# Start-up job order, finer transpose waits, and the hand-over into the first expert tile of the cross-attention and MoE kernel

A Trainium2 kernel in raw Bass, reviewed for correctness before it was run.

## The reference

~~~python
import numpy as np
import jax
import jax.numpy as jnp
def _softmax(x, axis=-1):
    return jax.nn.softmax(x, axis=axis)
def _gelu(x):
    return jax.nn.gelu(x, approximate=True)
def _silu(x):
    return jax.nn.silu(x)
def _sigmoid(x):
    return jax.nn.sigmoid(x)
def _layernorm(x, axis=-1, eps=1e-05):
    m = jnp.mean(x, axis=axis, keepdims=True)
    v = jnp.var(x, axis=axis, keepdims=True)
    return (x - m) / jnp.sqrt(v + eps)
def _scatter_add(tgt, idx, src, axis=0):
    return tgt.at[idx].add(src)
def _segment_sum(src, seg, n):
    return jax.ops.segment_sum(src, seg, n)
kernel_name = 'mk_xattn_ffn_d1_seqx_r4_236a9b'
def setup_inputs(seed: int=0):
    np.random.seed(seed)
    _w = jnp.asarray
    def _rec_inputs():
        import jax
        import jax.numpy as jnp
        _rk = jax.random.key(seed)
        x = -0.0002928 + 1 * jax.random.normal(jax.random.fold_in(_rk, 1), (2, 1024, 256), jnp.float32)
        _lenS = 1024 - jax.random.randint(jax.random.fold_in(_rk, 7), (2,), 0, max(1, 1024 // 4) + 1, jnp.int32)
        _lenS2 = 154 - jax.random.randint(jax.random.fold_in(_rk, 8), (2,), 0, max(1, 154 // 4) + 1, jnp.int32)
        _ctx_1024P = jax.random.normal(jax.random.fold_in(_rk, 11), (2, 16, 256), jnp.float32)
        _ctx_1024c = jax.random.dirichlet(jax.random.fold_in(_rk, 511), 0.3 * jnp.ones((16,), jnp.float32), (2, 154))
        _ctx_1024t = jnp.einsum('bsk,bkd->bsd', _ctx_1024c, _ctx_1024P)
        _ctx_1024t = _ctx_1024t * jax.lax.rsqrt(jnp.mean(jnp.square(_ctx_1024t)) + 1e-12) * 0.953939
        ctx_1024 = 0.000227908 + 0.99994 * (_ctx_1024t + 0.3 * jax.random.normal(jax.random.fold_in(_rk, 611), (2, 154, 256), jnp.float32))
        return (x, ctx_1024)
    x, ctx_1024 = _rec_inputs()
    def _L0_xattn_setup():
        import jax, jax.numpy as jnp
        import numpy as np
        HEADS = 16
        key = jax.random.key(seed)
        ks = jax.random.split(key, 6)
        b, n, m, dim = (2, 512, 128, 256)
        s = dim ** (-0.5)
        return {'x': jax.random.normal(ks[0], (b, n, dim), jnp.float32), 'mem': jax.random.normal(ks[1], (b, m, dim), jnp.float32), 'Wq': jax.random.normal(ks[2], (dim, dim), jnp.float32) * s, 'Wkv': jax.random.normal(ks[3], (dim, 2 * dim), jnp.float32) * s, 'Wout': jax.random.normal(ks[4], (dim, dim), jnp.float32) * s, 'bout': jnp.zeros((dim,), jnp.float32)}
    _L0_xattn_all = _L0_xattn_setup()
    _L0_xattn_in = {k: v for k, v in _L0_xattn_all.items() if k in ('Wq', 'Wkv', 'Wout', 'bout')}
    del _L0_xattn_all
    def _L0_ffn_setup():
        import jax, jax.numpy as jnp
        import numpy as np
        key = jax.random.key(seed)
        k0, k1, k2, k3 = jax.random.split(key, 4)
        B, S, D, F, E = (8, 512, 256, 512, 8)
        x = jax.random.normal(k0, (B, S, D), dtype=jnp.float32)
        Wg = jax.random.normal(k1, (D, E), dtype=jnp.float32) * 0.02
        W1 = jax.random.normal(k2, (E, D, F), dtype=jnp.float32) * 0.02
        W2 = jax.random.normal(k3, (E, F, D), dtype=jnp.float32) * 0.02
        return {'x': x, 'Wg': Wg, 'W1': W1, 'W2': W2}
    _L0_ffn_all = _L0_ffn_setup()
    _L0_ffn_in = {k: v for k, v in _L0_ffn_all.items() if k in ('Wg', 'W1', 'W2')}
    del _L0_ffn_all
    return {'x': x, 'ctx_1024': ctx_1024, 'L0_xattn_Wq': _L0_xattn_in['Wq'], 'L0_xattn_Wkv': _L0_xattn_in['Wkv'], 'L0_xattn_Wout': _L0_xattn_in['Wout'], 'L0_xattn_bout': _L0_xattn_in['bout'], 'L0_ffn_Wg': _L0_ffn_in['Wg'], 'L0_ffn_W1': _L0_ffn_in['W1'], 'L0_ffn_W2': _L0_ffn_in['W2']}
def reference(x, ctx_1024, L0_xattn_Wq, L0_xattn_Wkv, L0_xattn_Wout, L0_xattn_bout, L0_ffn_Wg, L0_ffn_W1, L0_ffn_W2):
    import jax
    import jax.numpy as jnp
    def _L0_xattn_ref(x, mem, Wq, Wkv, Wout, bout):
        import jax, jax.numpy as jnp
        import numpy as np
        HEADS = 16
        b, n, dim = x.shape
        h = HEADS
        d = dim // h
        scale = d ** (-0.5)
        mem_len = mem.shape[1]
        q = x @ Wq
        xc = jnp.concatenate((mem, x), axis=1)
        kv = xc @ Wkv
        k, v = jnp.split(kv, 2, axis=-1)
        def to_heads(t):
            bb, nn, _ = t.shape
            return t.reshape(bb, nn, h, d).transpose(0, 2, 1, 3)
        q, k, v = (to_heads(q), to_heads(k), to_heads(v))
        dots = jnp.einsum('bhid,bhjd->bhij', q, k) * scale
        j = dots.shape[-1]
        i_idx = jnp.arange(n)[:, None]
        j_idx = jnp.arange(j)[None, :]
        mask = j_idx > i_idx + mem_len
        dots = jnp.where(mask[None, None], -jnp.inf, dots)
        attn = jax.nn.softmax(dots, axis=-1)
        out = jnp.einsum('bhij,bhjd->bhid', attn, v)
        out = out.transpose(0, 2, 1, 3).reshape(b, n, dim)
        return out @ Wout + bout
    def _L0_ffn_ref(x, Wg, W1, W2):
        import jax, jax.numpy as jnp
        import numpy as np
        B, S, D = x.shape
        E = Wg.shape[1]
        T = B * S
        cap = max(1, T // E)
        xt = x.reshape(T, D)
        logits = xt @ Wg
        probs = jax.nn.softmax(logits, axis=-1)
        pT = probs.T
        _, top_idx = jax.lax.top_k(pT, cap)
        sel = jnp.zeros((E, T), dtype=bool).at[jnp.arange(E)[:, None], top_idx].set(True)
        masked = jnp.where(sel, pT, -jnp.inf)
        assigned = sel.any(axis=0)
        tok2exp = jnp.where(assigned, jnp.argmax(masked, axis=0), jnp.argmax(pT, axis=0))
        weights = jnp.take_along_axis(probs, tok2exp[:, None], axis=1)[:, 0]
        out = jnp.zeros_like(xt)
        for e in range(E):
            gate = jnp.where(tok2exp == e, weights, 0.0)
            h = jax.nn.gelu(xt @ W1[e], approximate=False) @ W2[e]
            out = out + gate[:, None] * h
        return out.reshape(B, S, D)
    x = x + _L0_xattn_ref(_layernorm(x, axis=-1), ctx_1024, L0_xattn_Wq, L0_xattn_Wkv, L0_xattn_Wout, L0_xattn_bout)
    x = x + _L0_ffn_ref(_layernorm(x, axis=-1), L0_ffn_Wg, L0_ffn_W1, L0_ffn_W2)
    return x
_drawn_inputs = setup_inputs
def setup_inputs(seed=0):
    import zlib
    import numpy as np
    out = dict(_drawn_inputs(seed))
    spreads = {'L0_xattn_bout': (0.0, 0.1)}
    factors = {'L0_ffn_Wg': 4.095, 'L0_ffn_W1': 3.907, 'L0_ffn_W2': 3.83}
    for name, (base, spread) in spreads.items():
        noise = np.random.default_rng([zlib.crc32(name.encode()), seed]).standard_normal(out[name].shape)
        drawn = base * np.exp(spread * noise) if base else spread * noise
        out[name] = jnp.asarray(drawn.astype(out[name].dtype))
    for name, factor in factors.items():
        out[name] = (out[name] * factor).astype(out[name].dtype)
    return out
~~~

## The kernel before

This version passed the check below.

Parts that the change does not touch are left out, as marked.

~~~python
from contextlib import ExitStack
import concourse.bass as bass
from concourse import mybir
F32 = mybir.dt.float32
BF16 = mybir.dt.bfloat16
I32 = mybir.dt.int32
U32 = mybir.dt.uint32
U16 = mybir.dt.uint16
ALU = mybir.AluOpType
ACT = mybir.ActivationFunctionType
AX = mybir.AxisListType
P = 128
NB = 2
S = 1024
M = 154
D = 256
KT = D // P
H = 16
HD = D // H
NG = 4
GH = H // NG
J = M + S
JT = -(-J // P)
JP = JT * P
QT = S // P
T = NB * S
TT = T // P
E = 8
F = 512
FT = F // P
CAP = T // E
NS = (T + E * (P - 1)) // P + 1
SCALE = float(HD) ** -0.5
EPS = 1e-5
NPROD = 6
STAGE_CUT = 3
QPART = [0, 0, 1, 1, 0, 2]
KPART = [0, 1, 0, 1, 2, 0]
NPIECES = 10
NREM = 3
NSQ = 6
SCALE_CUTS = 4
XW = 2 * D
RING = 4
XRING = 6
NST = 3
NS = -(-NS // RING) * RING
NS_MOST = (T // P + E // 2) // RING * RING
RUN = 4
KROWS = NPROD * HD
SROWS = KROWS + 2
VC = 32
SAFE = 70.0
NEG = -1.0e30
def first_query(t):
    return max(0, t * P - M)
STEP_TILES = [[0], [5, 6], [4, 7], [3, 8, 9], [1], [2]]
assert sorted(sum(STEP_TILES, [])) == list(range(JT))
STEPS = []
# ... lines 60 to 66 left out
NSTEP = len(STEPS)
# ... lines 68 to 75 left out
NPIECE = sum(len(max_pieces(qt)) for qt in range(QT))
# ... lines 77 to 87 left out
VALUE_PIECES = [halves(sorted(((t, a, z, c0 - q0) for (t, q0, c0) in step for (a, z) in split_at_bank(q0, S)),
# ... lines 89 to 91 left out
LAST = NB * NG - 1
SHORT = JT - 1
SHORT_KEYS = J - SHORT * P
assert SHORT_KEYS <= 32 and GH == 4 and any(len(tiles) > 1 and tiles[-1] == SHORT for tiles in STEP_TILES)
NARROW = STEP_TILES.index([1])
def xattn_ffn(nc, x, ctx, Wq, Wkv, Wout, bout, Wg, W1, W2, out, rows_d, qd, kd, sums_d, recs_d, force_shift=False):
    es = ExitStack()
    with es:
        def sb(name, shape, dt=F32):
            return es.enter_context(nc.sbuf_tensor(name, shape, dt))
        def sem(name):
            return es.enter_context(nc.semaphore(name))
# ... lines 104 to 109 left out
        VN = NB * JT * D
        v_all = wts[:, E * KT * F + E * FT * D - VN:].rearrange("p (b t n) -> p b t n", b=NB, t=JT)
        E_EARLY = (E * FT * D - VN) // (FT * D)
# ... lines 113 to 193 left out
        ps = es.enter_context(nc.psum_tensor("ps", [P, 4096], F32))
# ... lines 195 to 226 left out
        pad_done = sem("pad_done")
        tr_done = sem("tr_done")
        proj_ready = sem("proj_ready")
        hi_done = sem("hi_done")
# ... lines 231 to 302 left out
        gate_there = sem("gate_there")
        gate_v_done = sem("gate_v_done")
        gates_ready = sem("gates_ready")
        texp_done = sem("texp_done")
        tile_made = sem("tile_made")
        slots_ready = sem("slots_ready")
        idx_done = sem("idx_done")
        index_there = sem("index_there")
        first_done = sem("first_done")
        first_in = sem("first_in")
        fx_ready = sem("fx_ready")
        fx_done = sem("fx_done")
        fh_ready = sem("fh_ready")
        fg_done = sem("fg_done")
        fw_done = sem("fw_done")
        fv_done = sem("fv_done")
        fy_first = sem("fy_first")
        y_first = sem("y_first")
        fy_ready = sem("fy_ready")
        fy_done = sem("fy_done")
        def jobs_of(b):
            q = [[("q", b, m, n0, 512) for n0 in range(0, S, 512)] for m in range(KT)]
            k = [[("k", b, m, a, z - a) for (a, z) in ((0, M), (M, M + 512), (M + 512, J))] for m in range(KT)]
            v = [("v", b, t) for t in range(0, JT, 2)]
            flip = [[("t", b, q4, c) for c in range(KT)] for q4 in range(2)]
            return q, k, v, flip
        q0, k0, v0, flip0 = jobs_of(0)
        q1, k1, v1, flip1 = jobs_of(1)
        JOBS = ([("c", 0), ("c", 1), k0[0][0], k0[1][0]] + flip0[0] + [k1[0][0], k1[1][0],
                q0[0][0], v0[0], k0[0][1], ("s", 0), ("w", 0)] + flip0[1]
                + [v0[1], q0[0][1], k0[0][2], q0[1][0], k0[1][1], v0[2], q0[1][1], ("g", 0), k0[1][2], v0[3]] + flip1[0]
                + [v0[4], ("l", 0), q1[0][0]] + flip1[1]
                + [k1[0][1], ("m", 0), q1[1][0], ("n", 0), q1[0][1], k1[1][1], k1[0][2], v1[0], ("o", 0), q1[1][1], ("l", 1),
                   k1[1][2], v1[1], ("m", 1), v1[2], v1[3], v1[4], ("n", 1), ("o", 1)])
        NBK = 8
        def job_bank(jn):
            return bank((jn - len(JOBS)) % NBK)
        def flipped(b, end):
            q4s = min(end - M - 1, S - 1) // 512 + 1 if end > M else 0
            return 1 + max(i for i, jn in enumerate(TR) if JOBS[jn][1] == b and (JOBS[jn][0] == "c" or JOBS[jn][2] < q4s))
        QK = [n for n, j in enumerate(JOBS) if j[0] in "qk"]
        TR = [n for n, j in enumerate(JOBS) if j[0] in "tc"]
        def pieces_until(b, m):
            return 1 + max(i for i, jn in enumerate(QK) if JOBS[jn][1] == b and JOBS[jn][2] <= m)
        VJ = [n for n, j in enumerate(JOBS) if j[0] == "v"]
        PER_HALF = 5
        PER_B = PER_HALF * KT
        def n2_col(i):
            kind, b, m, n0, w = JOBS[QK[i]]
            return b * PER_B + m * PER_HALF + (n0 // 512 if kind == "q" else S // 512 + (n0 + 512 - M) // 512)
        assert sorted(n2_col(i) for i in range(len(QK))) == list(range(len(QK)))
        def stores(slot, n):
            return len([i for i in range(n) if i % NPIECES == slot])
        work_at = [0]
        def work(n):
            a = mid[:, work_at[0]:work_at[0] + n]
            work_at[0] += n
            assert work_at[0] <= NB * NG * S
            return a
        of_tile = work(TT * NS // 2).bitcast(BF16).rearrange("p (t n) -> p t n", t=TT)
        token_v = work(2 * TT * NS // 2).bitcast(BF16).rearrange("p (t c n) -> p t c n", t=TT, c=2)
        gate_v = work(TT * 3 * NS // 2).bitcast(BF16).rearrange("p (t c n) -> p t c n", t=TT, c=3)
        in_tile = [work(RUN * P // 2).bitcast(BF16).rearrange("p (c i) -> p c i", i=RUN) for _ in range(TT // RUN)]
        xT_sb = [work(D) for _ in range(2)]
        hT_sb = [work(F) for _ in range(2)]
        y_sb = [work(D) for _ in range(RING)]
        first_x = y_sb[RING - 1]
        xs_sb = [work(XW) for _ in range(XRING)]
        WTILES = list(range(QT)) + [12, 13, 14, 15, 8, 9, 10, 11]
        WBANK = [0, 1, 2, 3, 1, 7, 2, 3] + [1, 7, 2, 3] * 2
        BACK = [0, 6]
        HC = GH * HD
# ... lines 375 to 377 left out
        TE = TT * E
        route = [[v_st[i][:, :, :, :].rearrange("p t h c -> p (t h c)"), 0] for i in range(2)]
        route.append([flat[:, 2 * QT * D:2 * QT * D + JT * GH * VC], 0])
        def rwork(i, n):
            buf, at = route[i]
            route[i][1] += n
            assert route[i][1] <= JT * GH * VC
            return buf[:, at:at + n]
        r_probs = rwork(0, TE)
        r_keep = rwork(0, TE)
# ... lines 388 to 429 left out
        LOW = 14
        WEIGHTS = [[float(1 << sh) for sh in range(14, -1, -2)], [float(1 << sh) / (2 << LOW) for sh in range(LOW - 2, -1, -2)]]
        UPPER = len(WEIGHTS[0])
        ROUNDS = UPPER + len(WEIGHTS[1])
        r_cmp = [flat[:, FT * D * 6 + i * P:FT * D * 6 + (i + 1) * P] for i in range(2 * UPPER)]
        TO_TILES = float(3 << 29)
        APART = 4096.0
# ... lines 437 to 454 left out
        def _(sp):
# ... lines 456 to 554 left out
                    second_weights(range(g - 2, g - 1))
            sp.wait_ge(v_in, 2 * NG)
            second_weights(range(E_EARLY, E))
            rd = rows_d.rearrange("(t p) n -> p t n", p=P)
            def rows_away(c, src):
                sp.dma_start(rd[:, 4 * c:4 * c + 4, 0:D], src).then_inc(rows_sent, 16)
                sp.dma_start(rd[:, 4 * c:4 * c + 4, D:2 * D], xres[:, 4 * c:4 * c + 4, :]).then_inc(rows_sent, 16)
            for n, c in enumerate(range(4)):
                sp.wait_ge(xn2s_done, 4 * n + 4)
                rows_away(c, (xn2a if c < 2 else xn2b)[:, 4 * (c % 2):4 * (c % 2) + 4, :])
            sp.wait_ge(texp_done, 2)
            fl = sp.value_load(more[0:1, 0:1], min_val=0, max_val=1)
            for u in range(RING):
                sp.wait_ge(sent[u], 16 * (NS_MOST // RING))
            with sp.If(fl > 0):
                for u in range(RING):
                    sp.wait_ge(sent[u], 16 * (NS // RING))
        @blk.gpsimd
        def _(pool):
            nc.gpsimd.memset(ones_b[:, :], 1.0).then_inc(ones_made, 1)
            nc.gpsimd.memset(zeros_b[:, :], 0.0).then_inc(ones_made, 1)
            nc.gpsimd.memset(mean_f, -1.0 / D).then_inc(mean_made, 1)
            nc.gpsimd.memset(wgc, 0.0).then_inc(mean_made, 1)
            nc.gpsimd.memset(ident[:, :], 0.0).then_inc(ident_made, 1)
            pool.wait_ge(ident_made, 1)
            nc.gpsimd.affine_select(out=ident[:, :], in_=ident[:, :], compare_op=ALU.not_equal, fill=1.0,
                                    base=0, pattern=[[-1, P]], channel_multiplier=1).then_inc(ident_made, 1)
            nc.gpsimd.memset(eps_c[:, :], EPS).then_inc(eps_made, 1)
            nc.gpsimd.iota(icol, pattern=[[1, P]], base=0, channel_multiplier=0).then_inc(iota_made, 1)
            nc.gpsimd.iota(irow[:, :], pattern=[[0, 1]], base=0, channel_multiplier=1).then_inc(iota_made, 1)
# ... lines 585 to 659 left out
            for half in range(2):
                pool.wait_ge(cand_made, 1 + UPPER * half)
                for n, w in enumerate(WEIGHTS[half]):
                    if n + 1 < UPPER:
                        for j in range(1, 3):
# ... lines 665 to 689 left out
            def give(k):
                pool.sem_inc(index_there, 1)
                if k in (NS_MOST - 1, NS - 1):
                    pool.wait_ge(y_first, 1 if k == NS_MOST - 1 else 2)
                pool.wait_ge(fy_done, k + 1 + 2)
                pool.indirect_dma_start(out_rows, bass.IndirectOffsetOnAxis(slot_tok[:, k:k + 1], 0), y_sb[k % RING], None,
                                        bounds_check=token_end, oob_is_err=False).then_inc(sent[k % RING], 16)
            for k in [1, 2, 0] + list(range(3, XRING)):
                take(k)
            for k in range(NS_MOST):
                if k + XRING < NS_MOST:
                    pool.wait_ge(fy_done, k + 1 + 2)
                    take(k + XRING)
                give(k)
            pool.wait_ge(texp_done, 2)
            fl = pool.value_load(more[0:1, 0:1], min_val=0, max_val=1)
            with pool.If(fl > 0):
                for k in range(NS_MOST, NS):
                    take(k)
                for k in range(NS_MOST, NS):
                    give(k)
        @blk.scalar
        def _(act):
            def root(c):
                act.wait_ge(ve_done, c + 1)
                nc.scalar.activation(rstd[:, 4 * c:4 * c + 4], ve[:, 4 * c:4 * c + 4], ACT.Sqrt).then_inc(sqrt_done, 1)
            act.wait_ge(ones_made, 1)
            nc.scalar.activation(warm[:, 0:1], ones_b[0:1, 0:1], ACT.Sqrt)
            act.dma_start(ctx_sb[:, :, 0, :], ctx[:, 0:P, :].rearrange("b p d -> p b d")).then_inc(ctx_in, 16)
            act.dma_start(ctx_sb[0:M - P, :, 1, :], ctx[:, P:M, :].rearrange("b p d -> p b d")).then_inc(ctx_in, 16)
            root(0)
            nqk = nt = 0
            part_due = None
            def square(i):
                w = JOBS[QK[i]][4]
                act.wait_ge(hi_done, i + 1)
                if i >= NSQ:
                    act.wait_ge(norm_done, i - NSQ + 1)
                nc.scalar.activation(sq[:, i % NSQ, 0:w], piece[:, i % NPIECES, 0, 0:w], ACT.Square).then_inc(sq_done, 1)
            for jn, job in enumerate(JOBS):
                if job[0] in "nosgm":
                    continue
                act.wait_ge(proj_ready, jn + 1)
                bk, b = job_bank(jn), job[1]
                if job[0] == "t":
                    q4, k = job[2], job[3]
                    nc.scalar.copy(xcT[:, b, k, M + 512 * q4:M + 512 * q4 + 512], bk).then_inc(tr_done, 1)
                    nt += 1
                    if nt == KT:
                        root(1)
                elif job[0] == "w":
                    nc.scalar.copy(woT, bk.rearrange("p (k n) -> p k n", k=KT)).then_inc(woT_done, 1)
                elif job[0] == "l":
                    nc.scalar.copy(lxT, bk[:, 0:S // 4]).then_inc(lxT_done, 1)
                elif job[0] == "c":
                    nc.scalar.copy(xcT[:, b, :, 0:M], bk[:, 0:KT * M].rearrange("p (k n) -> p k n", k=KT)).then_inc(tr_done, 1)
                elif job[0] == "v":
                    nc.scalar.copy(v_all[:, b, job[2]:job[2] + 2, :], bk.rearrange("p (t n) -> p t n", t=2)).then_inc(vcopy_done, 1)
                else:
                    w, sl = job[4], nqk % NPIECES
                    if nqk >= NPIECES:
                        act.wait_ge(qk_out[sl], 16 * (nqk // NPIECES))
                    nc.scalar.copy(piece[:, sl, 0, 0:w], bk[:, 0:w]).then_inc(hi_done, 1)
                if part_due is not None:
                    square(part_due)
# ... lines 755 to 764 left out
            def exps(g0):
                for s in range(NSTEP):
                    c0 = STEPS[s][0][2]
                    c1 = STEPS[s][-1][2] + S - STEPS[s][-1][1]
                    for r in range(GH):
                        end = c1 - SHORT_KEYS if STEPS[s][-1][0] == SHORT and r < GH - 1 else c1
                        act.wait_ge(st_ready, (g0 * NSTEP + s) * GH + r + 1)
                        if r == 0:
                            act.wait_ge(pv_done, g0 * NSTEP + s + 1)
                        nc.scalar.activation(pbuf[:, s % 2, r, c0:end], st_ps[(s * GH + r) % NST][:, c0:end], ACT.Exp,
                                             scale=SCALE).then_inc(exp_done, 1)
            for g in range(2 * NG):
                exps(g)
            def take_raw(n, half):
# ... lines 779 to 782 left out
                else:
                    act.wait_ge(pv_done, 2 * NG * NSTEP + 2)
                nc.scalar.copy(raw[:, 512 * half:512 * half + 512], o_ps[:, 512 * half:512 * half + 512]).then_inc(last_raw, 1)
            def take_back(n, half):
                act.wait_ge(back_ready, n + 1)
                nc.scalar.copy(pk[GH * HD:P, 1, 1, 512 * half:512 * half + 512],
                               bank(BACK[half])[GH * HD:P, :]).then_inc(back_done, 1)
            def normal(t):
# ... lines 791 to 802 left out
            nc.scalar.activation(r_probs, r_probs, ACT.Exp).then_inc(lexp_done, 1)
            act.sem_inc(fx_done, 2)
            act.sem_inc(fg_done, 2)
            nc.scalar.activation(warm[:, 3:4], ones_b[0:1, 0:1], ACT.Sign)
# ... lines 807 to 827 left out
            act.wait_ge(gate_cut, 4)
            act.wait_ge(selT_read, 1)
            nc.scalar.copy(gate_ps, r_gs).then_inc(gate_there, 1)
            act.wait_ge(texp_done, 2)
            act.wait_ge(w1_in, 16 * E)
            def ffn_w(k):
                e = act.value_load(r_texp[0:1, k:k + 1], min_val=0, max_val=E - 1)
                act.wait_ge(fh_ready, k + 1)
                nc.scalar.copy(w1c_sb[k % 2], w1_sb[:, bass.ds(e * (KT * F), KT * F)]).then_inc(fw_done, 1)
            def ffn_x(k):
                act.wait_ge(fx_ready, k + 1)
                act.wait_ge(fh_ready, k + 1)
                nc.scalar.copy(xT_sb[k % 2], bank(k % 2)[:, 0:D]).then_inc(fx_done, 1)
            def ffn_h(k):
                act.wait_ge(fh_ready, k + 1 + 2)
                act.wait_ge(fy_ready, k + 1)
                nc.scalar.activation(hT_sb[k % 2], bank(2 + k % 2), ACT.Gelu).then_inc(fg_done, 1)
            def tiles(k0, k1):
                ffn_w(k0)
                ffn_x(k0)
                ffn_w(k0 + 1)
                ffn_x(k0 + 1)
                for k in range(k0, k1):
                    ffn_h(k)
                    if k0 < k < k1 - 1:
                        ffn_x(k + 1)
                    if k + 2 < k1:
                        ffn_w(k + 2)
            tiles(0, NS_MOST)
            fl = act.value_load(more[0:1, 0:1], min_val=0, max_val=1)
            with act.If(fl > 0):
                tiles(NS_MOST, NS)
        @blk.tensor
        def _(pe):
# ... lines 862 to 865 left out
            def free_bank(jn):
                if jn in VJ:
                    pe.wait_ge(vcopy_done, VJ.index(jn) + 1)
                elif jn in TR:
                    pe.wait_ge(tr_done, TR.index(jn) + 1)
                elif jn in QK:
                    pe.wait_ge(lo_done, QK.index(jn) + 1)
# ... lines 873 to 881 left out
                    pe.wait_ge(lx_done, JOBS[jn][1] + 1)
                elif JOBS[jn][0] == "n":
                    pe.wait_ge(over_done, JOBS[jn][1] + 1)
                else:
                    pe.wait_ge(flag_done, JOBS[jn][1] + 1)
            def shifted(b):
                pe.wait_ge(flag_done, b + 1)
                return pe.value_load(flag[0:1, b:b + 1], min_val=0, max_val=1)
            def unused(n):
                for _ in range(n):
                    nc.tensor.matmul(job_bank(NBK - 1)[:, 0:P], ones_b[:, :], ones_b[:, :], start=True, stop=True)
            pe.wait_ge(ones_made, 1)
            unused(60)
            for jn, job in enumerate(JOBS[:-2]):
                b, bk = job[1], job_bank(jn)
                if jn == len(JOBS) - 3:
                    fl = shifted(0)
                if jn >= NBK:
                    free_bank(jn - NBK)
                if job[0] == "t":
                    q4, k = job[2], job[3]
                    for i in range(4):
                        pe.wait_ge(xn_done, b * QT + 4 * q4 + i + 1)
                        last = nc.tensor.transpose(bk[:, i * P:(i + 1) * P],
                                                   xn[:, b * QT + 4 * q4 + i, k * P:(k + 1) * P], ident[:, :])
                elif job[0] == "c":
                    pe.wait_ge(ident_made, 2)
                    pe.wait_ge(ctx_in, 32)
                    for k in range(KT):
                        nc.tensor.transpose(bk[:, k * M:k * M + P], ctx_sb[:, b, 0, k * P:(k + 1) * P], ident[:, :])
                        last = nc.tensor.transpose(bk[:, k * M + P:k * M + M],
                                                   ctx_sb[0:M - P, b, 1, k * P:(k + 1) * P], ident[0:M - P, 0:M - P])
                elif job[0] == "v":
                    t = job[2]
                    pe.wait_ge(wv_in, 16)
                    pe.wait_ge(pad_done, 1)
                    pe.wait_ge(tr_done, flipped(b, (t + 2) * P))
                    for i in range(2):
                        for k in range(KT):
# ... lines 921 to 939 left out
                elif job[0] == "l":
                    pe.wait_ge(wgc_done, 1)
                    pe.wait_ge(tr_done, flipped(b, J))
                    for k in range(KT):
                        for c in range(4):
# ... lines 945 to 960 left out
                elif job[0] == "n":
                    pe.wait_ge(heads_made, 1)
                    pe.wait_ge(bound_done, 2 * KT * (b + 1))
                    last = nc.tensor.matmul(bk[:, 0:2 * KT], heads[:, :], bpeak[:, b, :, :].rearrange("p m c -> p (m c)"),
                                            start=True, stop=True)
                elif job[0] == "o":
                    pe.wait_ge(over_done, b + 1)
                    last = nc.tensor.matmul(bk[0:1, 0:1], over[:, b:b + 1], ones_b[:, 0:1], start=True, stop=True)
                else:
                    m, n0, w = job[2:]
                    c0 = n0 + (M if job[0] == "q" else 0)
                    pe.wait_ge(wq_in if job[0] == "q" else wk_in, 16)
                    pe.wait_ge(tr_done, flipped(b, c0 + w))
                    for k in range(KT):
                        w_ap = (wq_sb if job[0] == "q" else wkv_sb)[:, k, m * P:(m + 1) * P]
                        last = nc.tensor.matmul(bk[:, 0:w], w_ap, xcT[:, b, k, c0:c0 + w],
                                                start=(k == 0), stop=(k == KT - 1))
                last.then_inc(proj_ready, 1)
            assert JOBS[-2:] == [("n", 1), ("o", 1)]
            for jn in range(len(JOBS) - NBK, len(JOBS) - NBK + 2):
                free_bank(jn)
            pe.wait_ge(low_done, len(QK))
            pe.wait_ge(ones_rows, 16 * 4)
            def scores(pa, s, r, g0):
                pe.wait_ge(exp_done, (g0 * NSTEP + s) * GH + r + 1)
                for (t, q0, c0) in STEPS[s]:
                    if t == SHORT:
# ... lines 988 to 999 left out
            def values(pa, s, g0, half):
                pieces = VALUE_PIECES[s][half]
                if s == 0:
# ... lines 1003 to 1007 left out
                    pe.wait_ge(exp_done, (g0 * NSTEP + s) * GH + GH + NST)
                elif s == NSTEP - 1 and half == 0:
                    assert all(a >= first_query(t) + P for (t, a, z, dc) in pieces)
                    pe.wait_ge(exp_done, (g0 * NSTEP + s) * GH + GH + NST)
# ... lines 1012 to 1064 left out
            def group(pa, g0, fl, before_g=None):
# ... lines 1066 to 1068 left out
                for s in range(NSTEP):
                    for r in range(NST):
                        if g0 == 0 and s == 0 and r > 0:
                            for jn in range(len(JOBS) - NBK + 2 * r, len(JOBS) - NBK + 2 * r + 2):
                                free_bank(jn)
                        scores(pa, s, r, g0)
                        if g0 == 0 and (s, r) == (0, NST - 1):
                            keep_first(4)
                        if g0 == 0 and (s, r) == (1, 0):
# ... lines 1078 to 1130 left out
            for n in range(8, TT):
# ... lines 1132 to 1134 left out
                wout(n)
            def keep_running(n):
                for _ in range(n):
                    nc.tensor.matmul(bank(4)[:, 0:P], ones_b[:, :], same_e[:, :], start=True, stop=True)
            keep_running(72)
            pe.wait_ge(probs_done, 1)
            nc.tensor.transpose(bank(0)[:, 0:P], r_probs, ident[:, :]).then_inc(pt_ready, 1)
            keep_running(12)
            for i in range(ROUNDS):
                at = bank(1 + i % 2)[:, 0:3]
# ... lines 1145 to 1148 left out
                nc.tensor.matmul(at[:, 0:2], same_e[:, :], cnt_d[:, 0:2], start=False, stop=True,
                                 skip_group_check=True).then_inc(tot_ready, 1)
                keep_running(11)
            at = bank(5)[:, 0:1]
            nc.tensor.matmul(at, ones_b[:, :], offset_b[:, 3:4], start=True, stop=False, skip_group_check=True)
# ... lines 1154 to 1157 left out
            nc.tensor.matmul(at, prev_e[:, :], eq_n[:, 0:1], start=False, stop=True, skip_group_check=True).then_inc(tot_ready, 1)
            keep_running(9)
            pe.wait_ge(sel_done, 1)
            nc.tensor.matmul(bank(6)[:, 0:P], r_sel, ident_2, start=True, stop=True).then_inc(selT_ready, 1)
            keep_running(18)
            pe.wait_ge(ind_done, 1)
            nc.tensor.matmul(bank(2)[:, 0:P], r_ind[:, TT:], ones_b[:, :], start=True, stop=True).then_inc(tot_there, 1)
# ... lines 1165 to 1170 left out
            nc.tensor.matmul(rank, r_tot, prev_s, start=False, stop=False, skip_group_check=True)
            keep_running(6)
            pe.wait_ge(size_done, 1)
            nc.tensor.matmul(rank, r_size, lower_e, start=False, stop=True, skip_group_check=True).then_inc(rank_ready, 1)
            keep_running(28)
            pe.wait_ge(tile_v_done, 1)
            nc.tensor.matmul(bank(3)[:, 0:2 * NS], ones_b[:, :], none_v, start=True, stop=False, skip_group_check=True)
            pe.wait_ge(row_v_done, 1)
            for t in range(TT):
                pe.wait_ge(tile_made, t // RUN + 1)
                last = nc.tensor.matmul(bank(3)[:, 0:2 * NS], in_tile[t // RUN][:, :, t % RUN],
                                        token_v[:, t, :, :].rearrange("p c n -> p (c n)"), start=False, stop=(t == TT - 1),
                                        skip_group_check=True)
            last.then_inc(slots_ready, 1)
            keep_running(36)
            pe.wait_ge(gate_v_done, 1)
            for t in range(TT):
                last = nc.tensor.matmul(bank(5)[:, 0:3 * NS], in_tile[t // RUN][:, :, t % RUN],
                                        gate_v[:, t, :, :].rearrange("p c n -> p (c n)"), start=(t == 0), stop=(t == TT - 1))
            last.then_inc(gates_ready, 1)
            keep_running(14)
            def ffn_xt(k):
                if k == 0:
                    pe.wait_ge(first_in, 16)
                else:
                    pe.wait_ge(xs_in[k % XRING], 16 * (k // XRING + 1))
                pe.wait_ge(fx_done, k + 1)
                rows = xs_sb[k % XRING] if k else first_x
                for kk in range(KT):
                    last = nc.tensor.transpose(bank(k % 2)[:, kk * P:(kk + 1) * P], rows[:, kk * P:(kk + 1) * P],
                                               ident[:, :])
                last.then_inc(fx_ready, 1)
            def ffn_w1(k, chunks=range(FT)):
                pe.wait_ge(fw_done, k + 1)
                pe.wait_ge(fx_done, k + 1 + 2)
                pe.wait_ge(fg_done, k + 1)
                for c in chunks:
                    for kk in range(KT):
                        last = nc.tensor.matmul(bank(2 + k % 2)[:, c * P:(c + 1) * P],
                                                w1c_sb[k % 2][:, kk * F + c * P:kk * F + (c + 1) * P],
                                                xT_sb[k % 2][:, kk * P:(kk + 1) * P], start=(kk == 0), stop=(kk == KT - 1))
                if c == FT - 1:
                    last.then_inc(fh_ready, 1)
            def ffn_w2(k, cuts=1):
                pe.wait_ge(fv_done, k + 1)
                pe.wait_ge(fg_done, k + 1 + 2)
                pe.wait_ge(fy_done, k + 1)
                w = D // cuts
# ... lines 1219 to 1223 left out
            pe.wait_ge(texp_done, 2)
            def tiles(k0, k1):
                ffn_xt(k0)
                if k0 == 0:
                    keep_running(6)
                ffn_w1(k0, range(FT - 2))
                ffn_xt(k0 + 1)
                ffn_w1(k0, range(FT - 2, FT))
                for k in range(k0, k1):
                    if k + 1 < k1:
                        ffn_w1(k + 1)
                    if k + 2 < k1:
                        ffn_xt(k + 2)
                    ffn_w2(k, 2 if k == k1 - 1 else 1)
            tiles(0, NS_MOST)
            fl = pe.value_load(more[0:1, 0:1], min_val=0, max_val=1)
            with pe.If(fl > 0):
                tiles(NS_MOST, NS)
        @blk.vector
        def _(v):
# ... lines 1244 to 1310 left out
            EARLY = 4
# ... lines 1312 to 1443 left out
            def take_maxima(pa, g0):
# ... lines 1445 to 1453 left out
                hi = shift[:, :, :, 0].rearrange("p q h -> p h q")
                nc.vector.tensor_reduce(mrow, mx, AX.X, ALU.max, negate=True).then_inc(sh_done[pa], 1)
                v.wait_ge(sh_done[pa], g0 // 2 * 3 + 1)
                nc.vector.tensor_copy(hi, mrow[:, :, :]).then_inc(sh_done[pa], 1)
# ... lines 1458 to 1603 left out
            i = 0
            for half, weights in enumerate(WEIGHTS):
                if half == 1:
                    nc.vector.scalar_tensor_tensor(r_key[1], r_key[0], cand[:, :], r_low, ALU.subtract, ALU.add).then_inc(cand_made, 1)
                    v.wait_ge(cand_made, i + 1)
                for n, w in enumerate(weights):
                    for j in range(1, 3):
                        if n == 0:
# ... lines 1612 to 1626 left out
                    moved = nc.vector.tensor_scalar(ndig[:, :], bank(1 + i % 2)[:, 0:3], float(CAP) - 0.5, nxt[:, :] if n else 0.75,
                                                    ALU.is_ge, ALU.add, accum_out=cand[:, :])
                    if n + 1 < len(weights) or half == 1:
                        moved.then_inc(cand_made, 1)
                        v.wait_ge(cand_made, i + 2)
# ... lines 1632 to 1650 left out
            v.wait_ge(selT_read, 1)
            seq(nc.vector.tensor_tensor_scan(r_peak, r_keep, r_held, 0.0, ALU.mult, ALU.max))
            nc.vector.tensor_tensor(r_ind3[:, 1:, :], peak3.rearrange("p t e -> p e t"),
                                    peak3[:, :, E - 1:E].rearrange("p t e -> p e t").broadcast_to([P, E, TT]), ALU.is_equal).then_inc(ind_done, 1)
# ... lines 1655 to 1683 left out
                nc.vector.tensor_reduce(slot_tok[:, :], bank(3)[:, 0:2 * NS].rearrange("p (c n) -> p n c", c=2), AX.X,
                                        ALU.add).then_inc(idx_done, 1)
            v.wait_ge(dve_step, steps[0])
            tx = r_tx.rearrange("p (j e) -> p j e", e=E)
            seq(nc.vector.tensor_tensor(tx, r_end[:, None, :].broadcast_to([P, NS, E]),
                                        fcol[:, 0:NS, None].broadcast_to([P, NS, E]), ALU.is_le))
            seq(nc.vector.reduce_sum(r_exp, tx, AX.X))
            nc.vector.tensor_scalar(r_texp[:, :], r_exp, float(E - 1), None, ALU.min).then_inc(texp_done, 1)
            nc.vector.tensor_scalar(more[:, :], r_end[:, E - 1:E], float(NS_MOST), None, ALU.is_gt).then_inc(texp_done, 1)
            v.wait_ge(gate_there, 1)
            nc.vector.tensor_tensor(gate_v, of_tile[:, :, None, :].broadcast_to([P, TT, 3, NS]),
                                    gate_ps.rearrange("p c t -> p t c")[:, :, :, None].broadcast_to([P, TT, 3, NS]), ALU.mult).then_inc(gate_v_done, 1)
            v.wait_ge(gates_ready, 1)
            seq(nc.vector.tensor_scalar(slot_gate[:, :], bank(5)[:, 0:NS], 2.0, None, ALU.mult))
            for part in range(1, 3):
                seq(nc.vector.scalar_tensor_tensor(slot_gate[:, :], bank(5)[:, part * NS:(part + 1) * NS], 2.0, slot_gate[:, :],
                                                   ALU.mult, ALU.add))
            def ffn_y(k, lasts=0):
                a = 0
                v.wait_ge(xs_in[k % XRING], 16 * (k // XRING + 1))
                if k >= RING:
                    v.wait_ge(sent[k % RING], 16 * (k // RING))
                if lasts:
                    a = D // 2
                    v.wait_ge(fy_first, lasts)
                    nc.vector.scalar_tensor_tensor(y_sb[k % RING][:, 0:a], bank(6 + k % 2)[:, 0:a], slot_gate[:, k:k + 1],
                                                   xs_sb[k % XRING][:, D:D + a], ALU.mult, ALU.add).then_inc(y_first, 1)
                v.wait_ge(fy_ready, k + 1 + 2)
                nc.vector.scalar_tensor_tensor(y_sb[k % RING][:, a:], bank(4 if a else 6 + k % 2)[:, 0:D - a], slot_gate[:, k:k + 1],
                                               xs_sb[k % XRING][:, D + a:XW], ALU.mult, ALU.add).then_inc(fy_done, 1)
            def ffn_v(k):
                e = v.value_load(r_texp[0:1, k:k + 1], min_val=0, max_val=E - 1)
                v.wait_ge(fy_ready, k + 1)
                nc.vector.tensor_copy(w2c_sb[k % 2], w2_sb[:, bass.ds(e * (FT * D), FT * D)]).then_inc(fv_done, 1)
            def tiles(k0, k1):
                for k in range(k0, k0 + 2):
                    ffn_v(k)
                for k in range(k0, k1):
                    ffn_y(k, 0 if k < k1 - 1 else 1 if k1 == NS_MOST else 2)
                    if k + 2 < k1:
                        ffn_v(k + 2)
            v.wait_ge(w2_in, 16 * E)
            v.wait_ge(rows_sent, 16 * 2 * (TT // 4))
            v.wait_ge(texp_done, 2)
            tiles(0, NS_MOST)
            v.wait_ge(texp_done, 2)
            fl = v.value_load(more[0:1, 0:1], min_val=0, max_val=1)
            with v.If(fl > 0):
                tiles(NS_MOST, NS)
_INS = ["x", "ctx_1024", "L0_xattn_Wq", "L0_xattn_Wkv", "L0_xattn_Wout", "L0_xattn_bout",
        "L0_ffn_Wg", "L0_ffn_W1", "L0_ffn_W2"]
_OUTS = [((NB, S, D), "float32")]
_SCRATCH = [("token_rows", (T, XW), F32),
# ... lines 1737 to 1740 left out
def kernel(**inputs):
# ... lines 1742 to 1746 left out
    for name in _INS:
        a = _np.ascontiguousarray(inputs[name])
        arrays[f"in_{name}"] = a
        args.append(nc.dram_tensor(f"in_{name}", a.shape, mybir.dt.from_np(a.dtype), kind="ExternalInput").ap())
    for i, (shape, dtype) in enumerate(_OUTS):
        args.append(nc.dram_tensor(f"out_{i}", shape, mybir.dt.from_np(_np.dtype(dtype)), kind="ExternalOutput").ap())
    for name, shape, dtype in _SCRATCH:
        args.append(nc.dram_tensor(name, shape, dtype, kind="Internal").ap())
    xattn_ffn(nc, *args)
    r = _run(nc, [arrays], core_ids=[0])
    return r.results[0]["out_0"]
~~~

## The change

The change trims idle time at the start of the kernel, at the entry to the expert FFN, and at the tail. The context DMAs are issued before the ScalarE warm-up. One context-only key projection moves ahead of the first x transposes, and each q/k matmul waits only for the half of `xcT` it reads. For the first FFN tile, the copy of the transposed rows out of PSUM is divided between ScalarE and VectorE, with a new semaphore `x_half_done` for the VectorE half. Fewer filler matmuls are issued, and SP evaluates its branch before the final store waits.

~~~diff
--- before.py
+++ after.py
@@ -311,8 +311,9 @@
         first_done = sem("first_done")
         first_in = sem("first_in")
         fx_ready = sem("fx_ready")
         fx_done = sem("fx_done")
+        x_half_done = sem("x_half_done")
         fh_ready = sem("fh_ready")
         fg_done = sem("fg_done")
         fw_done = sem("fw_done")
         fv_done = sem("fv_done")
@@ -327,20 +328,21 @@
             flip = [[("t", b, q4, c) for c in range(KT)] for q4 in range(2)]
             return q, k, v, flip
         q0, k0, v0, flip0 = jobs_of(0)
         q1, k1, v1, flip1 = jobs_of(1)
-        JOBS = ([("c", 0), ("c", 1), k0[0][0], k0[1][0]] + flip0[0] + [k1[0][0], k1[1][0],
+        JOBS = ([("c", 0), ("c", 1), k0[0][0], k0[1][0], k1[0][0]] + flip0[0] + [k1[1][0],
                 q0[0][0], v0[0], k0[0][1], ("s", 0), ("w", 0)] + flip0[1]
                 + [v0[1], q0[0][1], k0[0][2], q0[1][0], k0[1][1], v0[2], q0[1][1], ("g", 0), k0[1][2], v0[3]] + flip1[0]
                 + [v0[4], ("l", 0), q1[0][0]] + flip1[1]
                 + [k1[0][1], ("m", 0), q1[1][0], ("n", 0), q1[0][1], k1[1][1], k1[0][2], v1[0], ("o", 0), q1[1][1], ("l", 1),
                    k1[1][2], v1[1], ("m", 1), v1[2], v1[3], v1[4], ("n", 1), ("o", 1)])
         NBK = 8
         def job_bank(jn):
             return bank((jn - len(JOBS)) % NBK)
-        def flipped(b, end):
+        def flipped(b, end, k=KT - 1):
             q4s = min(end - M - 1, S - 1) // 512 + 1 if end > M else 0
-            return 1 + max(i for i, jn in enumerate(TR) if JOBS[jn][1] == b and (JOBS[jn][0] == "c" or JOBS[jn][2] < q4s))
+            return 1 + max(i for i, jn in enumerate(TR) if JOBS[jn][1] == b
+                           and (JOBS[jn][0] == "c" or JOBS[jn][2] < q4s - 1 or (JOBS[jn][2] < q4s and JOBS[jn][3] <= k)))
         QK = [n for n, j in enumerate(JOBS) if j[0] in "qk"]
         TR = [n for n, j in enumerate(JOBS) if j[0] in "tc"]
         def pieces_until(b, m):
             return 1 + max(i for i, jn in enumerate(QK) if JOBS[jn][1] == b and JOBS[jn][2] <= m)
@@ -563,13 +565,13 @@
                 sp.wait_ge(xn2s_done, 4 * n + 4)
                 rows_away(c, (xn2a if c < 2 else xn2b)[:, 4 * (c % 2):4 * (c % 2) + 4, :])
             sp.wait_ge(texp_done, 2)
             fl = sp.value_load(more[0:1, 0:1], min_val=0, max_val=1)
-            for u in range(RING):
-                sp.wait_ge(sent[u], 16 * (NS_MOST // RING))
             with sp.If(fl > 0):
                 for u in range(RING):
                     sp.wait_ge(sent[u], 16 * (NS // RING))
+            for u in range(RING):
+                sp.wait_ge(sent[u], 16 * (NS_MOST // RING))
         @blk.gpsimd
         def _(pool):
             nc.gpsimd.memset(ones_b[:, :], 1.0).then_inc(ones_made, 1)
             nc.gpsimd.memset(zeros_b[:, :], 0.0).then_inc(ones_made, 1)
@@ -712,12 +714,12 @@
         def _(act):
             def root(c):
                 act.wait_ge(ve_done, c + 1)
                 nc.scalar.activation(rstd[:, 4 * c:4 * c + 4], ve[:, 4 * c:4 * c + 4], ACT.Sqrt).then_inc(sqrt_done, 1)
+            act.dma_start(ctx_sb[:, :, 0, :], ctx[:, 0:P, :].rearrange("b p d -> p b d")).then_inc(ctx_in, 16)
+            act.dma_start(ctx_sb[0:M - P, :, 1, :], ctx[:, P:M, :].rearrange("b p d -> p b d")).then_inc(ctx_in, 16)
             act.wait_ge(ones_made, 1)
             nc.scalar.activation(warm[:, 0:1], ones_b[0:1, 0:1], ACT.Sqrt)
-            act.dma_start(ctx_sb[:, :, 0, :], ctx[:, 0:P, :].rearrange("b p d -> p b d")).then_inc(ctx_in, 16)
-            act.dma_start(ctx_sb[0:M - P, :, 1, :], ctx[:, P:M, :].rearrange("b p d -> p b d")).then_inc(ctx_in, 16)
             root(0)
             nqk = nt = 0
             part_due = None
             def square(i):
@@ -836,9 +838,10 @@
                 nc.scalar.copy(w1c_sb[k % 2], w1_sb[:, bass.ds(e * (KT * F), KT * F)]).then_inc(fw_done, 1)
             def ffn_x(k):
                 act.wait_ge(fx_ready, k + 1)
                 act.wait_ge(fh_ready, k + 1)
-                nc.scalar.copy(xT_sb[k % 2], bank(k % 2)[:, 0:D]).then_inc(fx_done, 1)
+                w = D if k else D // 2
+                nc.scalar.copy(xT_sb[k % 2][:, 0:w], bank(k % 2)[:, 0:w]).then_inc(fx_done, 1)
             def ffn_h(k):
                 act.wait_ge(fh_ready, k + 1 + 2)
                 act.wait_ge(fy_ready, k + 1)
                 nc.scalar.activation(hT_sb[k % 2], bank(2 + k % 2), ACT.Gelu).then_inc(fg_done, 1)
@@ -890,9 +893,9 @@
             def unused(n):
                 for _ in range(n):
                     nc.tensor.matmul(job_bank(NBK - 1)[:, 0:P], ones_b[:, :], ones_b[:, :], start=True, stop=True)
             pe.wait_ge(ones_made, 1)
-            unused(60)
+            unused(44)
             for jn, job in enumerate(JOBS[:-2]):
                 b, bk = job[1], job_bank(jn)
                 if jn == len(JOBS) - 3:
                     fl = shifted(0)
@@ -969,10 +972,10 @@
                 else:
                     m, n0, w = job[2:]
                     c0 = n0 + (M if job[0] == "q" else 0)
                     pe.wait_ge(wq_in if job[0] == "q" else wk_in, 16)
-                    pe.wait_ge(tr_done, flipped(b, c0 + w))
                     for k in range(KT):
+                        pe.wait_ge(tr_done, flipped(b, c0 + w, k))
                         w_ap = (wq_sb if job[0] == "q" else wkv_sb)[:, k, m * P:(m + 1) * P]
                         last = nc.tensor.matmul(bk[:, 0:w], w_ap, xcT[:, b, k, c0:c0 + w],
                                                 start=(k == 0), stop=(k == KT - 1))
                 last.then_inc(proj_ready, 1)
@@ -1187,9 +1190,9 @@
             for t in range(TT):
                 last = nc.tensor.matmul(bank(5)[:, 0:3 * NS], in_tile[t // RUN][:, :, t % RUN],
                                         gate_v[:, t, :, :].rearrange("p c n -> p (c n)"), start=(t == 0), stop=(t == TT - 1))
             last.then_inc(gates_ready, 1)
-            keep_running(14)
+            keep_running(6)
             def ffn_xt(k):
                 if k == 0:
                     pe.wait_ge(first_in, 16)
                 else:
@@ -1202,8 +1205,10 @@
                 last.then_inc(fx_ready, 1)
             def ffn_w1(k, chunks=range(FT)):
                 pe.wait_ge(fw_done, k + 1)
                 pe.wait_ge(fx_done, k + 1 + 2)
+                if k == 0:
+                    pe.wait_ge(x_half_done, 1)
                 pe.wait_ge(fg_done, k + 1)
                 for c in chunks:
                     for kk in range(KT):
                         last = nc.tensor.matmul(bank(2 + k % 2)[:, c * P:(c + 1) * P],
@@ -1692,8 +1697,10 @@
             nc.vector.tensor_scalar(more[:, :], r_end[:, E - 1:E], float(NS_MOST), None, ALU.is_gt).then_inc(texp_done, 1)
             v.wait_ge(gate_there, 1)
             nc.vector.tensor_tensor(gate_v, of_tile[:, :, None, :].broadcast_to([P, TT, 3, NS]),
                                     gate_ps.rearrange("p c t -> p t c")[:, :, :, None].broadcast_to([P, TT, 3, NS]), ALU.mult).then_inc(gate_v_done, 1)
+            v.wait_ge(fx_ready, 1)
+            nc.vector.tensor_copy(xT_sb[0][:, D // 2:D], bank(0)[:, D // 2:D]).then_inc(x_half_done, 1)
             v.wait_ge(gates_ready, 1)
             seq(nc.vector.tensor_scalar(slot_gate[:, :], bank(5)[:, 0:NS], 2.0, None, ALU.mult))
             for part in range(1, 3):
                 seq(nc.vector.scalar_tensor_tensor(slot_gate[:, :], bank(5)[:, part * NS:(part + 1) * NS], 2.0, slot_gate[:, :],
~~~

## The check

The check is the build for the chip, then a run in the instruction-level simulator with its race detector on. The run must end, and the outputs must be finite and agree with the reference within bounds. The ways it can end:

A. it passes
B. a data race: two accesses to the same memory (SBUF, PSUM or DRAM) that nothing orders, a PSUM bank conflict among them
C. a semaphore race: a wait that different increments can meet, or an increment or clear that is not ordered with a wait and can change what the wait sees
D. deadlock or hang: instructions wait on each other for ever, whether the build finds the cycle, the simulator stops, or the run times out
E. NaN or inf turns up in an output or on the way
F. wrong values: finite, but they differ from the reference by more than the check allows
G. a read of memory that was never written or still holds another tile's data, or an access out of bounds
H. the build refuses the kernel: no space, an operand or instruction that the hardware rules do not allow, or a check of the builder such as low-precision accumulation
I. the chip stops the program with an error

## The review, before the run

**Riskiest: the divided copy of tile 0.** PE transposes into `bank(0)[:, 0:256]` and raises `fx_ready` to 1.
- ScalarE then copies columns 0:128 (`w = D if k else D // 2`). VectorE copies columns 128:256 after `v.wait_ge(fx_ready, 1)`.
- Both reads follow the PE write, and the SBUF destinations are disjoint.
- Nothing orders the two reads against each other, and they touch one bank on the same partitions. The Trainium skill's PSUM page says two engines on the same bank and quadrant collide on the chip, reads against reads included.
- As a data race this is read against read, with no write and no value at stake. It fails only if the detector counts unordered reads of one bank as a conflict, and no line of code closes that question. This place deserves the least trust.

**Consumers of the divided copy.**
- `ffn_w1(0)` waits `fx_done >= 3` (the 2 preset by `act.sem_inc(fx_done, 2)` plus the ScalarE half) and `x_half_done >= 1`, so both halves are present. No unwritten bytes are read.
- Bank 0 is next written by `ffn_xt(2)`. PE issues it after `ffn_w1(0)`, so both reads are finished.
- `xT_sb[0]` is next written by `ffn_x(2)`, which waits `fh_ready >= 3`. That means `ffn_w1(0)` is done, which orders the VectorE write before it.
- The earlier contents of that `mid` region: VectorE has passed `gate_there` (ScalarE history) and `fx_ready` (PE history), so its new write is ordered as the ScalarE write was.
- `tiles(NS_MOST, NS)` starts at k=20, so `ffn_x` takes full width there.

**Deadlock at the new VectorE wait.**
- VectorE needs `fx_ready`. PE needs `gates_ready` issued (after `gate_v_done`), `texp_done >= 2`, `first_in` and `fx_done >= 1`.
- VectorE raises `gate_v_done` and `texp_done` before the new wait. `first_in` is fed by the row gather, which should need slot indices and stored rows, both produced earlier. `slot_gate`, computed later, is used only by `ffn_y`. No cycle is visible.

**Job order.** Jobs 4 to 7 become k1[0][0], t, t, k1[1][0].
- The order within `QK` and within `TR` is unchanged, so the indices for `piece`, `hi_done`, `lo_done`, `sq_done` and `tr_done` keep their meaning.
- k1[0][0] needs only `wk_in` and `tr_done >= 2`; ScalarE copies it without waiting on VectorE.
- Bank reuse shifts: job 12 now waits `lo_done >= 3` for job 4, and jobs 13 and 14 wait `tr_done` 3 and 4. Job 11 already waited `lo_done >= 2`. The third low piece needs job 4, so it should not depend on job 12 or later. The VectorE body around `EARLY = 4` is not shown, which leaves a small residue.

**`flipped(b, end, k)`.**
- For end = M, `q4s` is 0 and only the context job counts.
- For the first 512 columns of batch 0, k=0 gives `tr_done >= 3` and k=1 gives 4.
- For the second 512 columns, all of `q4 = 0` plus chunks up to k are required.
- The default k = KT-1 reproduces the old result for the `v` and `l` jobs. PE reads only `xcT[:, b, k]`, so the finer wait is sufficient. The accumulation pair stays in one bank with `start` then `stop`.

**Other edits.**
- The context DMAs move before `ones_made`; nothing earlier on ScalarE touches `ctx_sb`, and readers wait `ctx_in >= 32`.
- SP's final waits after the `If` still cover 16*5 per slot, and 16*6 inside the branch; every store is still awaited.
- `unused(44)` and `keep_running(6)` change only filler writes into scratch banks.
- Numerics are unchanged: both engines copy fp32.

Chances: A 56%, B 32%, C 2%, D 5%, E 1%, F 1%, G 1%, H 1%, I 1%.

Forecast: A

## The result

The version failed with a data race.

~~~text
PsumBankConflict: PSUM bank conflict (core 0): Activation READ(ps) and the earlier DVE READ(ps) both use PSUM bank 0, partitions 0-31, and nothing orders them: the earlier instruction is DVE instruction #619 and engine Activation is only synchronized with DVE instructions through #618. Two engines may not access one 2048-byte PSUM bank within the same 32-partition quadrant at the same time, reads included and whether or not their bytes overlap (here partitions 0-127 on DVE and 0-127 on Activation): the bank is one single-ported RAM per partition and the hardware does not arbitrate. On trn2 the NEFF runs to completion and NRT reports TRAINIUM_NC_ERROR_TYPE_PSUM_COLLISION (NRT_EXEC_COMPLETED_WITH_ERR, code 1004), a colliding read can return corrupted data and a colliding Activation or DVE write is mostly dropped; measured for every pairing of a PE write, an Activation read or write and a DVE read or write in one block, clean across quadrants and across banks. Order the two with a semaphore wait, or put them on different banks. (neuron-cc's scheduler fences such pairs, in a pass concourse does not run; Tile serializes the accesses to each PSUM bank.)
Prior Instruction I-10440 : DVE TensorCopy wait:S[fx_ready]>=1 out=[dt.float32@mid_set+2304:[[8192, 128], [1, 128]]] in=[dt.float32@ps_set+128:[[4096, 128], [1, 128]]]  update:S[x_half_done]++1
Current Instruction I-1736 : ACT TensorCopy wait:S[fh_ready]>=1 out=[dt.float32@mid_set+2176:[[8192, 128], [1, 128]]] in=[dt.float32@ps_set:[[4096, 128], [1, 128]]]  update:S[fx_done]++1
~~~

## The repair

A later version passed the same check. Against the failing version:

~~~diff
--- before.py
+++ after.py
@@ -1194,20 +1194,20 @@
             keep_running(6)
             def ffn_xt(k):
                 if k == 0:
                     pe.wait_ge(first_in, 16)
                 else:
                     pe.wait_ge(xs_in[k % XRING], 16 * (k // XRING + 1))
                 pe.wait_ge(fx_done, k + 1)
                 rows = xs_sb[k % XRING] if k else first_x
                 for kk in range(KT):
-                    last = nc.tensor.transpose(bank(k % 2)[:, kk * P:(kk + 1) * P], rows[:, kk * P:(kk + 1) * P],
-                                               ident[:, :])
+                    there = bank(k % 2)[:, kk * P:(kk + 1) * P] if k or kk < KT // 2 else bank(7)[:, kk * P - D // 2:(kk + 1) * P - D // 2]
+                    last = nc.tensor.transpose(there, rows[:, kk * P:(kk + 1) * P], ident[:, :])
                 last.then_inc(fx_ready, 1)
             def ffn_w1(k, chunks=range(FT)):
                 pe.wait_ge(fw_done, k + 1)
                 pe.wait_ge(fx_done, k + 1 + 2)
                 if k == 0:
                     pe.wait_ge(x_half_done, 1)
                 pe.wait_ge(fg_done, k + 1)
                 for c in chunks:
                     for kk in range(KT):
@@ -1693,19 +1693,19 @@
             seq(nc.vector.tensor_tensor(tx, r_end[:, None, :].broadcast_to([P, NS, E]),
                                         fcol[:, 0:NS, None].broadcast_to([P, NS, E]), ALU.is_le))
             seq(nc.vector.reduce_sum(r_exp, tx, AX.X))
             nc.vector.tensor_scalar(r_texp[:, :], r_exp, float(E - 1), None, ALU.min).then_inc(texp_done, 1)
             nc.vector.tensor_scalar(more[:, :], r_end[:, E - 1:E], float(NS_MOST), None, ALU.is_gt).then_inc(texp_done, 1)
             v.wait_ge(gate_there, 1)
             nc.vector.tensor_tensor(gate_v, of_tile[:, :, None, :].broadcast_to([P, TT, 3, NS]),
                                     gate_ps.rearrange("p c t -> p t c")[:, :, :, None].broadcast_to([P, TT, 3, NS]), ALU.mult).then_inc(gate_v_done, 1)
             v.wait_ge(fx_ready, 1)
-            nc.vector.tensor_copy(xT_sb[0][:, D // 2:D], bank(0)[:, D // 2:D]).then_inc(x_half_done, 1)
+            nc.vector.tensor_copy(xT_sb[0][:, D // 2:D], bank(7)[:, 0:D // 2]).then_inc(x_half_done, 1)
             v.wait_ge(gates_ready, 1)
             seq(nc.vector.tensor_scalar(slot_gate[:, :], bank(5)[:, 0:NS], 2.0, None, ALU.mult))
             for part in range(1, 3):
                 seq(nc.vector.scalar_tensor_tensor(slot_gate[:, :], bank(5)[:, part * NS:(part + 1) * NS], 2.0, slot_gate[:, :],
                                                    ALU.mult, ALU.add))
             def ffn_y(k, lasts=0):
                 a = 0
                 v.wait_ge(xs_in[k % XRING], 16 * (k // XRING + 1))
                 if k >= RING:
~~~

## Which parts matter

Each of these was run through the same check:

- only the part of the repair at lines 1203 to 1204 (from `last = nc.tensor.transpose(bank(k % 2)[:, kk * P:(kk + 1) * P], rows[:`) of the failing version: failed with a data race, as before
- only the part of the repair at lines 1702 to 1702 (from `nc.vector.tensor_copy(xT_sb[0][:, D // 2:D], bank(0)[:, D // 2:D]).the`) of the failing version: gave wrong values ("output 0 (2, 1024, 256): relative error 1.062e-01 (under 2e-2 is asked for); farthest at (0, 232, 232): -0.4248007833957672 for 2.559443473815918")

## Why

**The fault.** For the first expert tile, PE writes both transposed halves into one PSUM bank. `ffn_xt(0)` puts chunk kk=0 in columns 0:128 and kk=1 in columns 128:256 of `bank(0)`, then raises `fx_ready`. Two engines then read that bank:

- ScalarE, in `ffn_x(0)`: `nc.scalar.copy(xT_sb[k % 2][:, 0:w], bank(k % 2)[:, 0:w])`, with w = 128 for k = 0.
- VectorE: `nc.vector.tensor_copy(xT_sb[0][:, D // 2:D], bank(0)[:, D // 2:D])`.

ScalarE waits for `fx_ready` and `fh_ready` to reach 1, and VectorE waits for `fx_ready` to reach 1. Neither waits for the other. Their completions go to `fx_done` and `x_half_done`, and PE joins these only later, in `ffn_w1(0)`.

**How the message comes about.** The VectorE read starts at `ps_set+128` and the ScalarE read at `ps_set`, each 128 columns wide. A bank holds 512 fp32 columns, so both lie in bank 0, and both cover partitions 0-127. The destinations, `mid_set+2304` and `mid_set+2176`, are 128 elements apart and do not overlap. Only the shared bank is at issue.

The tool reports ScalarE as synchronized with DVE through #618, while the copy is #619. This fits the code. PE waits for `gate_v_done` before it comes to the transposes, so `fx_ready` passes to ScalarE the order of the `gate_v` multiply. The copy comes directly after that multiply in VectorE's code. That #618 is that multiply is an inference.

**The repair.** Two lines work as a pair.

- In `ffn_xt`, for k = 0 and kk = 1, `there` becomes `bank(7)[:, 0:128]`, because kk * P - D // 2 = 0.
- The VectorE copy now reads `bank(7)[:, 0:D // 2]`.

ScalarE reads bank 0 and VectorE reads bank 7, so the two copies can still run together. This cures the conflict: no shared bank remains, and the data goes where it is read.

The runs of parts show that both are needed.

- With the PE line alone, VectorE still reads bank 0 beside ScalarE, and the same kind of failure returns.
- With the VectorE line alone, the output is wrong, with relative error 1.062e-01. Bank 7 then never receives the transposed half, so half of the contraction for tile 0 uses whatever finite values the bank held. That line alone silences the race report without being right.

**What has nothing to do with it.** The repair leaves the rest of the change in place, and the repaired version passes. That covers the new job order, the finer `flipped` waits, the earlier context DMAs, the moved SP waits and the fewer filler matmuls. The semaphore `x_half_done` also stays and is still needed, since `ffn_w1(0)` reads the VectorE half.

**What is not settled.** Making ScalarE wait for `x_half_done` before its copy of tile 0 would also order the two reads. It would give up the overlap that the split is for. This was not run.

## On a chip

It would be expected to do harm if the copies overlap: both wait for the same increment of `fx_ready`, nothing keeps them apart after it, and the Trainium skill's PSUM page reports that overlapping ScalarE and VectorE reads of one bank and quadrant raise `PSUM_COLLISION` and mostly return wrong data, even at disjoint columns. The page's measurements and the tool message support this, but this kernel was not run on a chip, so whether its two copies overlap in time there is not shown.

## The review in hindsight

The review found the exact pair of instructions, showed that nothing orders them, quoted the rule that reads against reads collide, and named it the place of least trust. It then forecast A.

The step that went wrong is "As a data race this is read against read, with no write and no value at stake." It applied the ordinary rule for memory races to a single-ported bank, although a PSUM bank conflict counts as a data race under this check. The page it had just cited also says that colliding readers mostly get wrong data, so a value was at stake.

It added that "no line of code closes that question". The check's own list bears on it: B names a PSUM bank conflict among the data races, and the cited page counts reads against reads as collisions.

The kernel held a hint as well. When `ffn_y` takes the last tile in two halves, its second half comes from `bank(4 if a else 6 + k % 2)`, a bank different from the first half's. The new split kept both halves in bank 0.

The checks of the job order, `flipped`, the semaphore counts and the absence of deadlock agree with the repaired version, which keeps that code and passes.

## What to carry to other kernels

When a PSUM evacuation is divided between ScalarE and VectorE, check that the two parts lie in different banks or different 32-partition quadrants, or that a semaphore orders the copies. Disjoint columns do not help, and neither does the fact that both only read. Judge PSUM by bank and 32-partition quadrant, and look for a semaphore path between the two readers, not only from the writer to each. When a half moves to another bank, check what else touches that bank and how it is ordered, and change the producer and the consumer together: here one line alone still raced and the other alone gave wrong values.
